# A change to a kernel

A Trainium2 kernel in raw Bass. Each change is traced through the code before it is run; then its result is given, and at the end why.

## The inputs

From the reference program:

~~~python
kernel_name = 'mk_adaln_ffn_d2_seqx_r2_a3fd0e'
~~~

The reference program's inputs, by name, type and shape:

~~~text
x: float32 [32, 128, 2048]
itok_B_3_7: int32 [32]
itok_B_0_7: int32 [32]
itok_B_2182_4065: int32 [32]
_lenS: int32 [32]
L0_cond_A: float32 [8, 2048, 16]
L0_cond_B: float32 [8, 16, 2048]
L0_ffn_up: float32 [16, 128, 512]
L0_ffn_down: float32 [16, 512, 128]
L0_ffn_perm: int32 [2048]
L1_cond_W_sess: float32 [8, 128, 256]
L1_cond_b_sess: float32 [8, 256]
L1_cond_W2: float32 [256, 128]
L1_cond_b2: float32 [128]
L1_ffn_qweight: int32 [2048, 1536]
L1_ffn_weight_scale: float32 [2048, 1]
L1_ffn_weight_zero_point: float32 [2048, 1]
L1_ffn_bias: float32 [2048]
~~~

## The kernel

This version passes the check below. Parts that the changes do not touch are left out, as marked.

~~~python
from contextlib import ExitStack
import numpy as np
import concourse.bass as bass
from concourse import mybir
F32 = mybir.dt.float32
F32R = mybir.dt.float32r
BF16 = mybir.dt.bfloat16
F16 = mybir.dt.float16
I32 = mybir.dt.int32
ALU = mybir.AluOpType
ACT = mybir.ActivationFunctionType
P = 128
B, C, D = 32, 128, 2048
NA, R = 8, 16
H, M = 16, 512
NS, HID = 8, 256
NK = D // P
GB = 4
GT = GB * C
NG = B // GB
HQ = 4
NQ = H // HQ
MT = M // P
KG = 7 * R
NIT = NQ * NG
STEPS = NIT * HQ
UNROLL = 8
LAST = STEPS // UNROLL
AHEAD = 2
KC = NK // HQ
CREDIT = 1
def earlier(i, k, lag):
    i2, k2 = i + (k - lag) // UNROLL, (k - lag) % UNROLL
    if isinstance(i, int) and not 0 <= i2 < LAST:
        return None
    return i2, k2
def step_loop(engine, body, tail):
    for k in range(UNROLL):
        body(0, k, k // HQ + AHEAD)
    with engine.Fori(1, (NG - AHEAD) // 2) as i:
        for k in range(UNROLL):
            body(i, k, 2 * i + (k // HQ + AHEAD))
    with engine.Fori((NG - AHEAD) // 2, LAST) as i:
        for k in range(UNROLL):
            body(i, k, None)
    for k in range(tail):
        body(LAST, k, None)
def stage0_order(chunk, select, weights):
    pairs = {2: (0, 1), 3: (2,), 4: (3, 4), 5: (5, 6), 6: (7,)}
    for n in range(AHEAD * HQ):
        chunk(n // HQ, n % HQ)
        for pair in pairs.get(n, ()):
            weights(pair)
        if n % HQ == HQ - 1:
            select(n // HQ)
def wait(engine, sem, count):
    if not (isinstance(count, int) and count <= 0):
        engine.wait_ge(sem, count)
def build(nc, xT, adown, bdown, up, down, w_sess, b_sess, w2, b2, qw, dense, perm, perm_row,
          adapter, session, chan_len, time_len, ident, expand, rows, out):
    with ExitStack() as top:
        def sem(name):
            return top.enter_context(nc.semaphore(name))
        def sb(ctx, name, shape, dt):
            return ctx.enter_context(nc.sbuf_tensor(name, shape, dt))
        g_dram = nc.dram_tensor("g_parts", [H, 3, R, NA, M], BF16).ap()
        bx_dram = nc.dram_tensor("bx_parts", [NG, P, GT], BF16).ap()
        ws_dram = nc.dram_tensor("ws_parts", [NS * C + 1, 2 * HID], F32).ap()
        y_dram = nc.dram_tensor("y_rows", [NIT, P, HQ, GT], F32).ap()
        x1_dram = nc.dram_tensor("x1_rows", [NG * D, GT], F32).ap()
        ident_sb = sb(top, "ident_sb", [P, P], F32)
        rows_sb = sb(top, "rows_sb", [P, 2], F32)
        perm_sb = sb(top, "perm_sb", [P, NK], I32)
        shift = sb(top, "shift", [P, NK], I32)
        ysum = sb(top, "ysum", [P, STEPS], F32)
        dense_sb = sb(top, "dense_sb", [P, 3, NK], F32)
        nzero = sb(top, "nzero", [P, NK], F32)
        st01 = ExitStack()
        x_idx = sb(st01, "x_idx", [P, NIT, HQ], I32)
        w_idx = sb(st01, "w_idx", [P, NIT, GB], I32)
        ad_v = sb(st01, "ad_v", [P, NIT + 1, GB], I32)
        time_f = sb(st01, "time_f", [P, B], F32)
        permrow_f = sb(st01, "permrow_f", [P, D], F16)
        bias_v = sb(st01, "bias_v", [P, 2, B], F32)
        b2_sb = sb(st01, "b2_sb", [P, 1], F32)
        w2h = sb(st01, "w2h", [P, 2, P], F32R)
        w2l = sb(st01, "w2l", [P, 2, P], F32R)
        dwt = sb(st01, "dwt", [P, HQ, 2, MT, P], F32R)
        gw = sb(st01, "gw", [P, HQ, NA, M], BF16)
        bxw = sb(st01, "bxw", [P, 2, GT], BF16)
        xt = sb(st01, "xt", [P, 2, HQ, GT], F32)
        psum = top.enter_context(nc.psum_tensor("psum", [P, 8, 512], F32))
        s_small = sem("small_loaded")
        s_tab = sem("tables_ready")
        s_perm = sem("perm_loaded")
        s_up = [sem(f"up_loaded{n}") for n in range(2)]
        s_bld = sem("b_loaded")
# ... lines 98 to 107 left out
        s_bxa = sem("bx_chunk_added")
        s_bxe = sem("bx_copied")
# ... lines 110 to 119 left out
        s_tot = sem("y_totals")
# ... lines 121 to 144 left out
        xch_ = sb(st1, "x1c_h", [P, 2, GB, HQ * P], F32R)
        xcl_ = sb(st1, "x1c_l", [P, 2, GB, HQ * P], F32R)
        ws = sb(st1, "ws", [P, 2, GB, 2, HID], F32R)
        raw = sb(st1, "act_raw", [P, 3, 2, 512], F32)
        ah = sb(st1, "act_h", [P, 2, 2, 2, 512], F32R)
        al = sb(st1, "act_l", [P, 2, 2, 2, 512], F32R)
        mh = sb(st1, "mixer_h", [P, 2, 512], F32R)
        ml = sb(st1, "mixer_l", [P, 2, 512], F32R)
        yb = sb(st1, "y_biased", [P, 512], F32)
        ym = sb(st1, "y_masked", [P, 512], F32)
        yt = sb(st1, "y_turned", [P, HQ, P], F32)
        sx_idx = sb(st1, "step_x_idx", [P, 2, HQ], I32)
        sw_idx = sb(st1, "step_w_idx", [P, 2, GB], I32)
        stb = ExitStack()
        bcol = sb(stb, "bcol", [P, NK, P], F32)
        xch = sb(stb, "xch", [P, 2, KC // 2, GT], F32)
        bx_sb = sb(stb, "bx_sb", [P, GT], F32)
        bxp = sb(stb, "bxp", [P, 3, GT], BF16)
        sel = sb(stb, "sel", [P, GB, P], F32)
        expand_sb = sb(stb, "expand_sb", [P, P], F32)
        amask = sb(stb, "amask", [P, B], F32)
        stb.close()
        stc = ExitStack()
        draw = sb(stc, "draw", [P, HQ, MT * P], F32)
        stc.close()
        std = ExitStack()
        qraw = sb(std, "qraw", [P, 2, D], I32)
        std.close()
        st1.close()
        st01.close()
        U = [psum[:, 0:2, :], psum[:, 2:4, :]]
        DN, TX, YP, TY = (psum[:, b, :] for b in range(4, 8))
        s_gld = [sem(f"g_loaded{n}") for n in range(HQ)]
        s_bld1 = [sem(f"bx_loaded{n}") for n in range(2)]
        s_wld = [sem(f"w_loaded{n}") for n in range(2)]
        s_dld = sem("down_parts_ready")
        s_xld = [sem(f"x_rows_loaded{n}") for n in range(2)]
        s_x1st = [sem(f"x1_rows_stored{n}") for n in range(2)]
# ... lines 183 to 186 left out
        s_gl = sem("gelu_done")
# ... lines 188 to 192 left out
        s_xl = sem("x1c_split")
        s_m1 = sem("mixer_product")
        s_gl1 = sem("mixer_gelu")
        s_gh1 = sem("mixer_high")
        s_gs1 = sem("mixer_split")
        s_m2 = sem("y_product")
        s_yb = sem("y_bias_added")
        s_ym = sem("y_mask_applied")
        s_ty = sem("y_turned_product")
        s_ye = sem("y_turned_copied")
        s_yst = sem("y_stored")
        st2 = ExitStack()
        q_sb = sb(st2, "q_sb", [P, NK, D], F32R)
        sum_sb = sb(st2, "sum_sb", [P, NG, GT], F32)
        yr = sb(st2, "yr", [P, 4, GT], F32)
        yh = sb(st2, "yh", [P, 4, GT], F32R)
        yl = sb(st2, "yl", [P, 4, GT], F32R)
        ones = sb(st2, "ones", [P, P], F32)
        sdiag = sb(st2, "sdiag", [P, 2, GB, P], F32)
        ytot = sb(st2, "ytot", [P, B], F32)
        dt_ = sb(st2, "dense_t", [P, 8, GT], F32)
        x1r = sb(st2, "x1r", [P, 4, GT], F32)
        st2.close()
        s_ph2 = sem("stage1_done")
        s_q = [sem(f"q_rows_loaded{n}") for n in range(2)]
        s_qb = sem("q_bits")
        s_qf = sem("q_ready")
        s_sd = sem("sum_diag")
        s_sm = sem("sum_product")
        s_se = sem("sum_copied")
        s_yld = [sem(f"y_loaded{n}") for n in range(4)]
        s_yh = sem("y_high")
        s_ysp = sem("y_split")
        s_yu = sem("y_used")
# ... lines 227 to 233 left out
        SMALL = 16 * 13
        def wait_y_used(eng, g, half, k):
            hh = 2 * g + half
            if k >= 4:
                wait(eng, s_yu, hh * (NK - 1) + k - 3)
            elif not (isinstance(hh, int) and hh == 0):
                if k < 3:
                    eng.wait_ge(s_yu, (hh - 1) * (NK - 1) + k + NK - 3)
                else:
                    eng.wait_ge(s_acc, hh * 8)
        def enter_stage1(eng):
            eng.wait_ge(s_ph1, 4)
        @block.sync
        def _(sp):
            sp.dma_start(perm_sb[:], perm[:]).then_inc(s_perm, 16)
            sp.dma_start(bcol[:], bdown.rearrange("(k p) r -> p k r", p=P)).then_inc(s_bld, 16)
            def load_chunk(g, c):
                for h in range(2):
                    row = g * D + (c * KC + h * (KC // 2)) * P
                    row = row if isinstance(row, int) else sp.snap(row)
                    wait(sp, s_xcu, 2 * (HQ * g + c) + h - 1)
                    sp.dma_start(xch[:, h, :, :],
                                 xT[bass.ds(row, KC // 2 * P), :].rearrange("(k p) t -> p k t", p=P)).then_inc(s_xc[h], 16)
            def load_up(n):
                wait(sp, s_gmm, n - 1)
                sp.dma_start(up_sb[:, n % 2, :, :].rearrange("p h m -> p (h m)"),
                             up[:, n * 2 * M:(n + 1) * 2 * M]).then_inc(s_up[n % 2], 16)
            def load_down(q, dst):
                sp.dma_start(dst[:].rearrange("p a m -> p (a m)"),
                             down[:, q * HQ * MT * P:(q + 1) * HQ * MT * P]).then_inc(s_draw, 16)
            for n in range(AHEAD * HQ):
                load_chunk(n // HQ, n % HQ)
# ... lines 266 to 271 left out
            def load_bx(g, par, free, stored):
                g = g if isinstance(g, int) else sp.snap(g)
                if not (isinstance(stored, int) and stored == 0):
                    wait(sp, s_bst1, stored)
                    sp.sem_inc(s_sp_seen, 1)
                wait(sp, s_u, free)
                sp.dma_start(bxw[:, par, :],
                             bx_dram[bass.ds(g, 1), :, :].rearrange("o p m -> (o p) m")).then_inc(s_bld1[par], 16)
            for q in range(NQ):
                for hq in range(HQ):
                    h = q * HQ + hq
                    wait(sp, s_u, 2 * (STEPS // NQ * q - HQ + 1 + hq) if q else 0)
                    if h % 2 == 0:
                        sp.wait_ge(s_gst[h // 2 % 2], 48 * (h // 4 + 1))
# ... lines 286 to 289 left out
                def iteration(j, par):
                    it = NG * q + 2 * j + par
                    ahead = q == 0 and not (isinstance(j, int) and j == NG // 2 - 1)
                    if ahead:
                        for c in range(HQ):
                            load_chunk(it + AHEAD, c)
                    if not (isinstance(j, int) and it == NIT - 1):
                        last = isinstance(j, int) and j == NG // 2 - 1 and par == 1
                        load_bx((2 * j + par + 1) % NG, 1 - par, 2 * HQ * it, 0 if q or last else 64 * it)
# ... lines 299 to 315 left out
            def load_half(g, half):
                for k in range(NK):
                    n = k % 4
                    it = g + NG * (k // HQ)
                    it = it if isinstance(it, int) else sp.snap(it)
                    wait(sp, s_ysp, (2 * g + half) * NK + k - 3)
                    sp.dma_start(yr[:, n, :],
                                 y_dram[bass.ds(it, 1), :, k % HQ, :].rearrange("o p t -> (o p) t")).then_inc(s_yld[n], 16)
                    if 6 <= k < 14 and not (isinstance(g, int) and g == 0 and half == 0):
                        load_x1(g, half, k - 6)
            def load_x1(g, half, n):
                row = g * D + (half - 1) * 8 * P + n * P
                row = row if isinstance(row, int) else sp.snap(row)
                if n == 0 and isinstance(g, int):
                    sp.wait_ge(s_qf, NK)
                wait(sp, s_o, (2 * g + half - 1) * 8 + n - 3)
                sp.dma_start(x1r[:, n % 4, :], x1_dram[bass.ds(row, P), :]).then_inc(s_x1l[n % 4], 16)
            load_half(0, 0)
            load_half(0, 1)
# ... lines 335 to 342 left out
        def _(pool):
            pool.wait_ge(s_perm, 16)
            for k in range(NK):
                nc.gpsimd.indirect_dma_start(
                    arow[:, k, :], None, adown[:],
                    bass.IndirectOffsetOnAxis(ap=perm_sb[:, k:k + 1], axis=0)).then_inc(s_apg, 16)
            pool.wait_ge(s_apg, 16 * NK)
            pool.wait_ge(s_tab, 1)
            def gather_x(it, par, n):
                nc.gpsimd.tensor_copy(sx_idx[:, par, :], x_idx[:, bass.ds(it, 1), :].rearrange("p o h -> p (o h)")).then_inc(s_idx, 1)
                pool.wait_ge(s_idx, n)
                pool.sem_inc(s_seen, 1)
                for hq in range(HQ):
                    nc.gpsimd.indirect_dma_start(
                        xt[:, par, hq, :], None, xT[:],
                        bass.IndirectOffsetOnAxis(ap=sx_idx[:, par, hq:hq + 1], axis=0)).then_inc(s_xld[par], 16)
            def gather_w(it, par, n):
                nc.gpsimd.tensor_copy(sw_idx[:, par, :], w_idx[:, bass.ds(it, 1), :].rearrange("p o h -> p (o h)")).then_inc(s_idx, 1)
                pool.wait_ge(s_idx, n)
                pool.sem_inc(s_seen, 1)
                for b in range(GB):
                    nc.gpsimd.indirect_dma_start(
                        ws[:, par, b, :, :].rearrange("p x h -> p (x h)").bitcast(F32), None, ws_dram[:],
                        bass.IndirectOffsetOnAxis(ap=sw_idx[:, par, b:b + 1], axis=0)).then_inc(s_wld[par], 16)
            def scatter_x1(it, par, hq):
                pool.wait_ge(s_x1, HQ * it + hq + 1)
                pool.sem_inc(s_seen, 1)
                nc.gpsimd.indirect_dma_start(
                    x1_dram[:], bass.IndirectOffsetOnAxis(ap=sx_idx[:, par, hq:hq + 1], axis=0),
                    xt[:, par, hq, :], None).then_inc(s_x1st[par], 16)
            pool.sem_inc(s_ph1, 1)
            gather_x(0, 0, 1)
# ... lines 375 to 378 left out
            def down_parts(q, hq):
                pool.wait_ge(s_draw, 16 * (q + 1))
                nc.gpsimd.tensor_copy(dwt[:, hq, 0, :, :].rearrange("p m d -> p (m d)"), draw[:, hq, :]).then_inc(s_dpart, 1)
                pool.wait_ge(s_dpart, (q - 1) * HQ + hq + 1)
                nc.gpsimd.tensor_tensor(dwt[:, hq, 1, :, :].rearrange("p m d -> p (m d)"), draw[:, hq, :],
                                        dwt[:, hq, 0, :, :].rearrange("p m d -> p (m d)").bitcast(F32),
                                        ALU.subtract).then_inc(s_dld, 1)
            def iteration(it, par, quad):
# ... lines 387 to 395 left out
                if not (isinstance(it, int) and it == NIT - 1):
                    wait(pool, s_m1, HQ * it)
                    pool.sem_inc(s_seen, 1)
                    gather_w(it + 1, 1 - par, 2 * it + 5 if not (isinstance(it, int) and it >= NIT - 2) else 2 * NIT)
            def store_bx(g):
                pool.wait_ge(s_bsp, g + 1)
                pool.sem_inc(s_seen, 1)
                for lo, part in ((0, 0), (32, 1), (64, 2), (96, 0)):
                    pool.dma_start(bx_dram[bass.ds(g, 1), lo:lo + 32, :].rearrange("o p t -> (o p) t"),
                                   bxp[lo:lo + 32, part, :]).then_inc(s_bst1, 16)
            def gather_q(k):
                nc.gpsimd.indirect_dma_start(
                    qraw[:, k % 2, :], None, qw[:],
                    bass.IndirectOffsetOnAxis(ap=perm_sb[:, k:k + 1], axis=0)).then_inc(s_q[k % 2], 16)
            for q in range(NQ):
                def pair(j):
                    for par in range(2):
                        it = NG * q + 2 * j + par
                        iteration(it, par, q if isinstance(j, int) and j == NG // 2 - 1 and par == 1 else None)
                        if q == 0 and not (isinstance(j, int) and j == NG // 2 - 1):
                            store_bx(it + AHEAD)
                pair(0)
                with pool.Fori(1, NG // 2 - 1) as j:
                    pair(j)
                if q == NQ - 1:
                    pool.wait_ge(s_dld, H)
                    gather_q(0)
                    gather_q(1)
                pair(NG // 2 - 1)
            for par in range(2):
                pool.wait_ge(s_x1st[par], 16 * HQ * NIT // 2)
            pool.sem_inc(s_ph2, 1)
            pool.wait_ge(s_ph2, 4)
            for k in range(2, NK):
                pool.wait_ge(s_qf, k - 1)
                gather_q(k)
            with pool.Fori(0, 2 * NG) as hh:
                for n in range(8):
                    row = pool.snap(hh * 8 * P + n * P)
                    pool.wait_ge(s_o, hh * 8 + n + 1)
                    pool.sem_inc(s_seen, 1)
                    pool.dma_start(out[bass.ds(row, P), :], dt_[:, n, :]).then_inc(s_os[n], 16)
        @block.tensor
        def _(pe):
            pe.wait_ge(s_bld, 16)
            def weights(g):
                par = g % 2
                pe.wait_ge(s_up[par], 16 * (g // 2 + 1))
                pe.wait_ge(s_acol, g + 1)
                wait(pe, s_gsp, g - 1)
                for n in range(2):
                    mm = nc.tensor.matmul(psum[:, 2 * par + n, :], acol[:, par, n, :], up_sb[:, par, n, :],
                                          start=True, stop=True)
                mm.then_inc(s_gmm, 1)
            def bx_chunk(g, c):
                n = HQ * g + c
                wait(pe, s_bxa, n)
                for k in range(KC):
                    h = k // (KC // 2)
                    if k % (KC // 2) == 0:
                        pe.wait_ge(s_xc[h], 16 * (n + 1))
                    mm = nc.tensor.matmul(TY, bcol[:, c * KC + k, :], xch[:, h, k % (KC // 2), :],
                                          start=(k == 0), stop=(k == KC - 1))
                    if k % (KC // 2) == KC // 2 - 1:
                        mm.then_inc(s_xcu, 1)
            def bx_select(g):
                pe.wait_ge(s_bxa, HQ * (g + 1))
                pe.wait_ge(s_sel, g + 1)
                if isinstance(g, int) and g < AHEAD:
                    wait(pe, s_bxe, g)
                for b in range(GB):
                    mm = nc.tensor.matmul(YP[:, b * C:(b + 1) * C], sel[:, b, :],
                                          bx_sb[:, b * C:(b + 1) * C], start=True, stop=True)
                mm.then_inc(s_bxs, 1)
            stage0_order(bx_chunk, bx_select, weights)
            pe.wait_ge(s_bxe, AHEAD)
            pe.wait_ge(s_gsp, H // 2)
            pe.sem_inc(s_ph1, 1)
# ... lines 474 to 476 left out
            chosen = [None] * GB
            def load_adapters(it, par):
                for b in range(GB):
                    pe.reg_load(regs[par][b], adapters[:, bass.ds(it * GB + b, 1)])
            def hidden(i, k, part):
                u = U[(k + part) % 2]
                for m in range(2):
                    for b in range(GB):
                        col = (2 * part + m) * P
                        g_tile = gw[0:KG, k % HQ, bass.ds(chosen[b], 1), col:col + P].rearrange("p o m -> p (o m)")
                        mm = nc.tensor.matmul(u[:, m, b * C:(b + 1) * C], g_tile,
                                              bxw[0:KG, k // HQ, b * C:(b + 1) * C], start=True, stop=True)
                mm.then_inc(s_u, 1)
            def step(i, k, group):
                s = UNROLL * i + k
                now, dn, tx = earlier(i, k, 0), earlier(i, k, 1), earlier(i, k, 2)
                m1, m2, ty = earlier(i, k, 6), earlier(i, k, 7), earlier(i, k, 8)
                if now:
                    if k % HQ == 0:
                        for b in range(GB):
                            chosen[b] = pe.snap(regs[k // HQ][b], min_val=0, max_val=NA - 1)
                        pe.wait_ge(s_bld1[k // HQ], 16 * (i + 1))
                    if k < HQ:
                        pe.wait_ge(s_gld[k], 64 * (i // (NG // 2) + 1))
                    wait(pe, s_gl, 2 * s)
                    hidden(i, k, 0)
                if tx:
                    j = UNROLL * tx[0] + tx[1]
                    pe.wait_ge(s_x1, j + 1)
                    wait(pe, s_xl, j)
                    for b in range(GB):
                        mm = nc.tensor.transpose(TX[:, b * C:(b + 1) * C],
                                                 xt[:, tx[1] // HQ, tx[1] % HQ, b * C:(b + 1) * C], ident_sb[:])
                    mm.then_inc(s_tx, 1)
                if now:
                    if earlier(i, k, 7):
                        pe.wait_ge(s_gl1, s - 6)
                    hidden(i, k, 1)
                if group is not None:
                    if ty:
                        wait(pe, s_ye, UNROLL * ty[0] + ty[1] + CREDIT)
                    bx_chunk(group, k % HQ)
                if dn:
# ... lines 520 to 524 left out
                    if not tx:
                        wait(pe, s_x1, j)
                    n = 0
                    for m in range(MT):
                        for w, a in ((0, ah), (1, ah), (0, al)):
                            mm = nc.tensor.matmul(DN, dwt[:, hq, w, m, :], a[:, dn[1] % 2, m // 2, m % 2, :],
                                                  start=(n == 0), stop=(n == 3 * MT - 1))
                            n += 1
                    mm.then_inc(s_dn, 1)
                if ty:
                    v = UNROLL * ty[0] + ty[1]
                    pe.wait_ge(s_ym, v + 1)
                    if group is None:
                        wait(pe, s_ye, v + CREDIT)
                    else:
                        pe.wait_ge(s_bxa, HQ * group + k % HQ + 1)
                    for t in range(HQ):
                        mm = nc.tensor.transpose(TY[:, t * P:(t + 1) * P], ym[:, t * P:(t + 1) * P], ident_sb[:])
                    mm.then_inc(s_ty, 1)
                if group is not None and k % HQ == HQ - 1:
                    bx_select(group)
                if now and k % HQ == HQ // 2:
                    load_adapters(2 * i + (k // HQ + 1), 1 - k // HQ)
                if m1:
                    v = UNROLL * m1[0] + m1[1]
                    par, b = m1[1] // GB, m1[1] % GB
                    if b == 0:
                        pe.wait_ge(s_wld[par], 16 * GB * (m1[0] + 1))
                        pe.wait_ge(s_xl, v + GB)
                    if now:
                        pe.wait_ge(s_gl, 2 * s + 1)
                    else:
                        pe.wait_ge(s_gl, 2 * STEPS)
                        pe.wait_ge(s_gl1, v - 1)
                    u = U[k % 2]
                    for x in range(2):
                        n = 0
                        for w, a in ((0, xch_), (1, xch_), (0, xcl_)):
                            mm = nc.tensor.matmul(u[:, x, :], ws[:, par, b, w, x * P:(x + 1) * P],
                                                  a[:, par, b, :], start=(n == 0), stop=(n == 2))
                            n += 1
                    mm.then_inc(s_m1, 1)
                if m2:
                    v = UNROLL * m2[0] + m2[1]
                    pe.wait_ge(s_gs1, v + 1)
                    if not ty:
                        wait(pe, s_yb, v)
                    if group is not None and k % HQ == HQ - 1:
                        pe.wait_ge(s_bxe, group + 1)
                    n = 0
                    for x in range(2):
                        for w, a in ((w2h, mh), (w2l, mh), (w2h, ml)):
                            mm = nc.tensor.matmul(YP, w[:, x, :], a[:, x, :],
                                                  start=(n == 0), stop=(n == 5))
                            n += 1
                    mm.then_inc(s_m2, 1)
            pe.sem_inc(s_m2, CREDIT)
            load_adapters(0, 0)
            step_loop(pe, step, 8)
            pe.sem_inc(s_ph2, 1)
            pe.wait_ge(s_ph2, 4)
            for g in range(NG):
                pe.wait_ge(s_sd, g + 2)
                nc.tensor.matmul(psum[:, g, :], ones[:], sdiag[:, g % 2, :, :].rearrange("p b t -> p (b t)"),
                                 start=True, stop=True).then_inc(s_sm, 1)
            def dense_group(g):
                for half in range(2):
                    for k in range(NK):
                        pe.wait_ge(s_qf, k + 1)
                        pe.wait_ge(s_ysp, g * 2 * NK + half * NK + k + 1)
                        for n in range(8):
                            if k == 0:
                                if half == 0 and isinstance(g, int):
                                    pe.wait_ge(s_se, n + 1)
                                else:
                                    pe.wait_ge(s_t, g * NK + half * 8 + n - 7)
# ... lines 601 to 605 left out
                            if k == NK - 1:
                                mm.then_inc(s_acc, 1)
                            elif n == 7:
                                mm.then_inc(s_yu, 1)
            dense_group(0)
            with pe.Fori(1, NG) as g:
                dense_group(g)
        @block.scalar
        def _(act):
# ... lines 615 to 622 left out
            def prepare(g):
                par = g % 2
                act.wait_ge(s_gmm, g + 1)
                wait(act, s_gst[par], 48 * (g // 2))
                nc.scalar.activation(gpart[:, par, 0, :, :], psum[:, 2 * par:2 * par + 2, :], ACT.Copy).then_inc(s_ghi, 1)
                act.wait_ge(s_gsp, g + 1)
                for part in range(3):
                    act.dma_start(g_dram[2 * g:2 * g + 2, part, :, :, :].rearrange("h r a m -> (r a) h m"),
                                  gpart[:, par, part, :, :]).then_inc(s_gst[par], 16)
            def bx_copy(g):
                act.wait_ge(s_bxs, g + 1)
                nc.scalar.activation(bx_sb[:], YP, ACT.Copy).then_inc(s_bxe, 1)
            def chunk(g, c):
                if (g, c) == (0, 1):
                    act.wait_ge(s_draw, 16)
                    nc.scalar.activation(dwt[:, :, 0, :, :].rearrange("p h m d -> p h (m d)"), draw0[:],
                                         ACT.Copy).then_inc(s_dhi, 1)
                if (g, c) == (1, 1):
                    act.wait_ge(s_wsp, 1)
                    act.dma_start(ws_dram[0:NS * C, :].rearrange("(s c) h -> c s h", c=C),
                                  wsp[:].rearrange("p s x h -> p s (x h)").bitcast(F32)).then_inc(s_wst, 16)
                    act.dma_start(ws_dram[NS * C:NS * C + 1, :], zrow[:]).then_inc(s_wst, 16)
            def select(g):
                bx_copy(g)
                act.wait_ge(s_bsp, g + 1)
                for lo, part in ((0, 0), (32, 1), (64, 2), (96, 0)):
                    act.dma_start(bx_dram[g, lo:lo + 32, :], bxp[lo:lo + 32, part, :]).then_inc(s_bst, 16)
# ... lines 650 to 656 left out
            def gelu(i, k, part):
                s = UNROLL * i + k
                wait(act, s_dn, s - 1)
                nc.scalar.activation(ah[:, k % 2, part, :, :], U[(k + part) % 2], ACT.Gelu)
                wait(act, s_gs, 2 * s - 1 + part)
                nc.scalar.activation(raw[:, part, :, :], U[(k + part) % 2], ACT.Gelu).then_inc(s_gl, 1)
            def step(i, k, group):
                s = UNROLL * i + k
# ... lines 665 to 669 left out
                if tx:
                    j = UNROLL * tx[0] + tx[1]
                    act.wait_ge(s_tx, j + 1)
                    if tx[1] % HQ == 0:
                        wait(act, s_m1, j - HQ)
                    dst = xch_[:, tx[1] // HQ, :, tx[1] % HQ * P:(tx[1] % HQ + 1) * P]
                    nc.scalar.activation(dst, TX.rearrange("p (b t) -> p b t", b=GB), ACT.Copy).then_inc(s_xh, 1)
                if now:
                    act.wait_ge(s_u, 2 * s + 2)
                    gelu(i, k, 1)
                if ty:
                    v = UNROLL * ty[0] + ty[1]
                    act.wait_ge(s_ty, v + 1)
                    wait(act, s_yst, 16 * v + CREDIT)
                    nc.scalar.activation(yt[:].rearrange("p a b -> p (a b)"), TY, ACT.Copy).then_inc(s_ye, 1)
                if group is not None and k % HQ == HQ - 1:
                    bx_copy(group)
                if m1:
                    v = UNROLL * m1[0] + m1[1]
                    act.wait_ge(s_m1, v + 1)
                    wait(act, s_gs1, v)
                    b = UNROLL * (m1[0] % (NG // 2)) + m1[1]
                    for x in range(2):
                        a = nc.scalar.activation(raw[:, 2, x, :], U[k % 2][:, x, :], ACT.Gelu,
                                                 bias=bias_v[:, x, bass.ds(b, 1)])
                    a.then_inc(s_gl1, 1)
                if ty:
                    act.wait_ge(s_ye, UNROLL * ty[0] + ty[1] + 1 + CREDIT)
                    y_dst = y_dram[bass.ds(2 * ty[0] + ty[1] // GB, 1), :, :, ty[1] % GB * C:(ty[1] % GB + 1) * C]
                    act.dma_start(y_dst.rearrange("o p k t -> (o p) k t"), yt[:]).then_inc(s_yst, 16)
                if m2:
                    v = UNROLL * m2[0] + m2[1]
                    act.wait_ge(s_m2, v + 1 + CREDIT)
                    wait(act, s_ym, v)
                    nc.scalar.activation(yb[:], YP, ACT.Identity, bias=b2_sb[:, 0:1]).then_inc(s_yb, 1)
            act.sem_inc(s_ye, CREDIT)
            act.sem_inc(s_yst, CREDIT)
            step_loop(act, step, 8)
            act.wait_ge(s_yst, 16 * STEPS + CREDIT)
            act.sem_inc(s_ph2, 1)
            act.wait_ge(s_ph2, 4)
            for bank in range(NG):
                act.wait_ge(s_sm, bank + 1)
                nc.scalar.activation(sum_sb[:, bank, :], psum[:, bank, :], ACT.Copy).then_inc(s_se, 1)
            def unpack(k):
                act.wait_ge(s_qb, k + 1)
                nc.scalar.activation(q_sb[:, k, :], qraw[:, k % 2, :], ACT.Copy).then_inc(s_qf, 1)
            def y_high(g, half, k):
                act.wait_ge(s_yld[k % 4], 16 * (8 * g + 4 * half + k // 4 + 1))
                wait_y_used(act, g, half, k)
                nc.scalar.activation(yh[:, k % 4, :], yr[:, k % 4, :], ACT.Copy).then_inc(s_yh, 1)
            def scale(g, half):
                for n in range(8):
                    nn = 8 * (1 - half) + n
                    act.wait_ge(s_t, (2 * g + half - 1) * 8 + n + 1)
                    nc.scalar.activation(dt_[:, n, :], dt_[:, n, :], ACT.Identity, bias=dense_sb[:, 2, nn:nn + 1],
                                         scale=dense_sb[:, 0, nn:nn + 1]).then_inc(s_du, 1)
            def half_group(g, half):
                for k in range(3):
                    y_high(g, half, k)
                scale(g, half)
                for k in range(3, NK):
                    y_high(g, half, k)
            unpack(0)
            for k in range(NK):
                if k + 1 < NK:
                    unpack(k + 1)
                y_high(0, 0, k)
            half_group(0, 1)
            with act.Fori(1, NG) as g:
                half_group(g, 0)
                half_group(g, 1)
            scale(NG, 0)
        @block.vector
        def _(dve):
            done = 0
            def own(instruction):
                nonlocal done
                done += 1
                instruction.then_inc(s_dv, 1)
            def after_own():
                dve.wait_ge(s_dv, done)
# ... lines 752 to 790 left out
            def prepare(g):
# ... lines 792 to 798 left out
                dve.wait_ge(s_ghi, g + 1)
                v.tensor_tensor(grest[:], psum[:, 2 * par:2 * par + 2, :], part[:, 0, :, :], ALU.subtract).then_inc(s_dv, 1)
                dve.wait_ge(s_dv, done + 2 * g + 1)
                v.tensor_copy(part[:, 1, :, :], grest[:]).then_inc(s_dv, 1)
# ... lines 803 to 833 left out
            def chunk(g, c):
                bx_add(g, c)
                if (g, c) == (0, 1):
                    tables()
                if (g, c) == (0, 3):
                    dve.wait_ge(s_dhi, 1)
                    v.tensor_tensor(dwt[:, :, 1, :, :].rearrange("p h m d -> p h (m d)"), draw0[:],
                                    dwt[:, :, 0, :, :].rearrange("p h m d -> p h (m d)").bitcast(F32),
                                    ALU.subtract).then_inc(s_dld, 1)
                    dve.sem_inc(s_dld, HQ - 1)
# ... lines 844 to 848 left out
            def low(par, slot, done_sem):
                v.tensor_tensor(al[:, par, slot, :, :], raw[:, slot, :, :],
                                ah[:, par, slot, :, :].bitcast(F32), ALU.subtract).then_inc(done_sem, 1)
            def step(i, k, group):
                s = UNROLL * i + k
                now, dn, tx = earlier(i, k, 0), earlier(i, k, 1), earlier(i, k, 2)
                m2, ym_item = earlier(i, k, 7), earlier(i, k, 8)
                if ym_item:
                    v3 = UNROLL * ym_item[0] + ym_item[1]
                    dve.wait_ge(s_yb, v3 + 1)
                    wait(dve, s_ty, v3)
                    b = UNROLL * (ym_item[0] % (NG // 2)) + ym_item[1]
                    v.scalar_tensor_tensor(ym[:], permrow_f[:, bass.ds(ym_item[0] // (NG // 2) * HQ * P, HQ * P)],
                                           time_f[:, bass.ds(b, 1)], yb[:], ALU.is_lt, ALU.mult,
                                           accum_out=ysum[:, bass.ds(v3, 1)]).then_inc(s_ym, 1)
                if m2:
                    v2 = UNROLL * m2[0] + m2[1]
                    dve.wait_ge(s_gl1, v2 + 1)
                    wait(dve, s_m2, v2 + CREDIT)
                    v.tensor_copy(mh[:], raw[:, 2, :, :]).then_inc(s_gh1, 1)
                    dve.wait_ge(s_gh1, v2 + 1)
                    v.tensor_tensor(ml[:], raw[:, 2, :, :], mh[:].bitcast(F32), ALU.subtract).then_inc(s_gs1, 1)
                if now:
                    dve.wait_ge(s_gl, 2 * s + 1)
                    wait(dve, s_dn, s - 1)
                    low(k % 2, 0, s_gs)
                if tx:
# ... lines 876 to 879 left out
                    v.tensor_tensor(xcl_[:, par, :, cols], TX.rearrange("p (b t) -> p b t", b=GB),
                                    xch_[:, par, :, cols].bitcast(F32), ALU.subtract).then_inc(s_xl, 1)
                if group is not None:
                    bx_add(group, k % HQ)
# ... lines 884 to 889 left out
                if now:
                    dve.wait_ge(s_gl, 2 * s + 2)
                    low(k % 2, 1, s_gs)
                if group is not None and k % HQ == HQ - 1:
                    bx_parts(group)
            step_loop(dve, step, 8)
            for watched, count in ((s_x1, STEPS), (s_ym, STEPS), (s_xl, STEPS), (s_gs1, STEPS)):
                dve.wait_ge(watched, count)
            dve.sem_inc(s_ph2, 1)
            def bits(k):
                dve.wait_ge(s_q[k % 2], 16 * (k // 2 + 1))
                v.tensor_scalar(qraw[:, k % 2, :], qraw[:, k % 2, :], shift[:, k:k + 1], 63,
                                ALU.logical_shift_right, ALU.bitwise_and).then_inc(s_qb, 1)
            bits(0)
            bits(1)
            dve.wait_ge(s_ph2, 4)
            v.memset(ones[:], 1.0).then_inc(s_sd, 1)
            n_tot = 0
            ys = ysum[:].rearrange("p (q b) -> p q b", b=B)
            for a, b in ((ys[:, 0, :], ys[:, 1, :]), (ytot[:], ys[:, 2, :]), (ytot[:], ys[:, 3, :])):
                v.tensor_tensor(ytot[:], a, b, ALU.add).then_inc(s_tot, 1)
                n_tot += 1
                dve.wait_ge(s_tot, n_tot)
            for g in range(NG):
                wait(dve, s_sm, g - 1)
                for b in range(GB):
                    a = v.tensor_scalar(sdiag[:, g % 2, b, :], ident_sb[:], ytot[:, g * GB + b:g * GB + b + 1], None, ALU.mult)
                a.then_inc(s_sd, 1)
            def y_low(g, half, k):
                dve.wait_ge(s_yh, (2 * g + half) * NK + k + 1)
                v.tensor_tensor(yl[:, k % 4, :], yr[:, k % 4, :], yh[:, k % 4, :].bitcast(F32),
                                ALU.subtract).then_inc(s_ysp, 1)
            def zero_point(g, half):
                last_g = g - 1 if half == 0 else g
                for n in range(8):
                    nn = 8 * (1 - half) + n
                    dve.wait_ge(s_acc, (2 * g + half - 1) * 8 + n + 1)
                    wait(dve, s_os[n], 16 * (2 * g + half - 1))
                    v.scalar_tensor_tensor(dt_[:, n, :], sum_sb[:, bass.ds(last_g, 1), :].rearrange("p o t -> p (o t)"),
                                           nzero[:, nn:nn + 1], psum[:, n, :], ALU.mult, ALU.add).then_inc(s_t, 1)
            def add_x1(g, half, n):
                e = (2 * g + half - 1) * 8 + n
                dve.wait_ge(s_du, e + 1)
                dve.wait_ge(s_x1l[n % 4], 16 * (2 * (2 * g + half - 1) + n // 4 + 1))
                v.tensor_tensor(dt_[:, n, :], dt_[:, n, :], x1r[:, n % 4, :], ALU.add).then_inc(s_o, 1)
            def half_group(g, half):
                for k in range(3):
                    y_low(g, half, k)
                zero_point(g, half)
                for k in range(3, NK):
                    y_low(g, half, k)
                    if 5 <= k < 13:
                        add_x1(g, half, k - 5)
            for k in range(NK):
                if 2 <= k + 1 < NK:
                    bits(k + 1)
                y_low(0, 0, k)
            half_group(0, 1)
            with dve.Fori(1, NG) as g:
                half_group(g, 0)
                half_group(g, 1)
            zero_point(NG, 0)
            for n in range(8):
                add_x1(NG, 0, n)
def kernel(x, itok_B_3_7, itok_B_0_7, itok_B_2182_4065, _lenS, L0_cond_A, L0_cond_B, L0_ffn_up, L0_ffn_down,
# ... lines 955 to 958 left out
    def spread(a):
        a = np.asarray(a)
        return np.ascontiguousarray(np.broadcast_to(a[None, :], (P, a.shape[0])))
    def columns(a):
        return np.asarray(a).reshape(NK, P).T
# ... lines 964 to 991 left out
    args = {name: nc.dram_tensor(name, a.shape, mybir.dt.from_np(a.dtype), kind="ExternalInput").ap()
            for name, a in arrays.items()}
    out = nc.dram_tensor("out", [NG * D, GT], F32, kind="ExternalOutput").ap()
# ... lines 995 to 998 left out
~~~

## The check

Each version is built for the chip and then run in the instruction-level simulator with its race detector on. The run must end, and the outputs must be finite and agree with the reference within bounds. A version can fail by a data race, a semaphore race, a deadlock, NaN or inf, wrong values, a read of memory that it has not written, or a refusal by the build. The simulator fills memory that was never written with NaN and refuses most reads of bytes that still belong to an earlier tile. The race detector takes semaphore waits and drains, with what follows from them, as order. Queue order serves between TensorE's matmuls and transposes, except in the row-tile case below; on another engine it does not order a compute instruction's write after an earlier compute instruction's read, whatever the distance. It also counts as data races, when nothing orders them, two engines on one PSUM bank and 32-partition quadrant, reads included; two matmuls from different row tiles of one tiling mode into one bank and quadrant; and two Pool instructions in which different Q7 cores both read or both write the same 16 partitions, the cores being counted from each operand's start partition. A wait on an engine's compute instruction covers its earlier compute instructions. Most reads of SBUF or PSUM bytes last written under another tensor's name are refused, padding included.

## Change 1, to the kernel above

~~~diff
--- before.py
+++ after.py
@@ -75,6 +75,8 @@
         ysum = sb(top, "ysum", [P, STEPS], F32)
         dense_sb = sb(top, "dense_sb", [P, 3, NK], F32)
         nzero = sb(top, "nzero", [P, NK], F32)
+        ones = sb(top, "ones", [P, P], F32)
+        ytot = sb(top, "ytot", [P, B], F32)
         st01 = ExitStack()
         x_idx = sb(st01, "x_idx", [P, NIT, HQ], I32)
         w_idx = sb(st01, "w_idx", [P, NIT, GB], I32)
@@ -85,7 +87,6 @@
         b2_sb = sb(st01, "b2_sb", [P, 1], F32)
         w2h = sb(st01, "w2h", [P, 2, P], F32R)
         w2l = sb(st01, "w2l", [P, 2, P], F32R)
-        dwt = sb(st01, "dwt", [P, HQ, 2, MT, P], F32R)
         gw = sb(st01, "gw", [P, HQ, NA, M], BF16)
         bxw = sb(st01, "bxw", [P, 2, GT], BF16)
         xt = sb(st01, "xt", [P, 2, HQ, GT], F32)
@@ -155,6 +156,8 @@
         yt = sb(st1, "y_turned", [P, HQ, P], F32)
         sx_idx = sb(st1, "step_x_idx", [P, 2, HQ], I32)
         sw_idx = sb(st1, "step_w_idx", [P, 2, GB], I32)
+        std = ExitStack()
+        dwt = sb(std, "dwt", [P, HQ, 2, MT, P], F32R)
         stb = ExitStack()
         bcol = sb(stb, "bcol", [P, NK, P], F32)
         xch = sb(stb, "xch", [P, 2, KC // 2, GT], F32)
@@ -167,9 +170,13 @@
         stc = ExitStack()
         draw = sb(stc, "draw", [P, HQ, MT * P], F32)
         stc.close()
-        std = ExitStack()
-        qraw = sb(std, "qraw", [P, 2, D], I32)
+        stq = ExitStack()
+        qraw = [sb(stq, f"qraw{n}", [P, D], I32) for n in range(2)]
+        stq.close()
         std.close()
+        sb(stq, "under_qraw2", [P, (2 * HQ * MT * P - D)], F32)
+        qraw.append(sb(stq, "qraw2", [P, D], I32))
+        stq.close()
         st1.close()
         st01.close()
         U = [psum[:, 0:2, :], psum[:, 2:4, :]]
@@ -207,14 +214,12 @@
         yr = sb(st2, "yr", [P, 4, GT], F32)
         yh = sb(st2, "yh", [P, 4, GT], F32R)
         yl = sb(st2, "yl", [P, 4, GT], F32R)
-        ones = sb(st2, "ones", [P, P], F32)
         sdiag = sb(st2, "sdiag", [P, 2, GB, P], F32)
-        ytot = sb(st2, "ytot", [P, B], F32)
         dt_ = sb(st2, "dense_t", [P, 8, GT], F32)
         x1r = sb(st2, "x1r", [P, 4, GT], F32)
         st2.close()
         s_ph2 = sem("stage1_done")
-        s_q = [sem(f"q_rows_loaded{n}") for n in range(2)]
+        s_q = [sem(f"q_rows_loaded{n}") for n in range(3)]
         s_qb = sem("q_bits")
         s_qf = sem("q_ready")
         s_sd = sem("sum_diag")
@@ -405,8 +410,8 @@
                                    bxp[lo:lo + 32, part, :]).then_inc(s_bst1, 16)
             def gather_q(k):
                 nc.gpsimd.indirect_dma_start(
-                    qraw[:, k % 2, :], None, qw[:],
-                    bass.IndirectOffsetOnAxis(ap=perm_sb[:, k:k + 1], axis=0)).then_inc(s_q[k % 2], 16)
+                    qraw[k % 3][:], None, qw[:],
+                    bass.IndirectOffsetOnAxis(ap=perm_sb[:, k:k + 1], axis=0)).then_inc(s_q[k % 3], 16)
             for q in range(NQ):
                 def pair(j):
                     for par in range(2):
@@ -422,12 +427,13 @@
                     gather_q(0)
                     gather_q(1)
                 pair(NG // 2 - 1)
+            gather_q(2)
             for par in range(2):
                 pool.wait_ge(s_x1st[par], 16 * HQ * NIT // 2)
             pool.sem_inc(s_ph2, 1)
             pool.wait_ge(s_ph2, 4)
-            for k in range(2, NK):
-                pool.wait_ge(s_qf, k - 1)
+            for k in range(3, NK):
+                pool.wait_ge(s_qf, k - 2)
                 gather_q(k)
             with pool.Fori(0, 2 * NG) as hh:
                 for n in range(8):
@@ -491,6 +497,49 @@
                 s = UNROLL * i + k
                 now, dn, tx = earlier(i, k, 0), earlier(i, k, 1), earlier(i, k, 2)
                 m1, m2, ty = earlier(i, k, 6), earlier(i, k, 7), earlier(i, k, 8)
+                def turn_y():
+                    v = UNROLL * ty[0] + ty[1]
+                    pe.wait_ge(s_ym, v + 1)
+                    if group is None:
+                        wait(pe, s_ye, v + CREDIT)
+                    else:
+                        pe.wait_ge(s_bxa, HQ * group + k % HQ + 1)
+                    for t in range(HQ):
+                        mm = nc.tensor.transpose(TY[:, t * P:(t + 1) * P], ym[:, t * P:(t + 1) * P], ident_sb[:])
+                    mm.then_inc(s_ty, 1)
+                def mixer_hidden():
+                    v = UNROLL * m1[0] + m1[1]
+                    par, b = m1[1] // GB, m1[1] % GB
+                    if b == 0:
+                        pe.wait_ge(s_wld[par], 16 * GB * (m1[0] + 1))
+                        pe.wait_ge(s_xl, v + GB)
+                    if now:
+                        pe.wait_ge(s_gl, 2 * s + 1)
+                    else:
+                        pe.wait_ge(s_gl, 2 * STEPS)
+                        pe.wait_ge(s_gl1, v - 1)
+                    u = U[k % 2]
+                    for x in range(2):
+                        n = 0
+                        for w, a in ((0, xch_), (1, xch_), (0, xcl_)):
+                            mm = nc.tensor.matmul(u[:, x, :], ws[:, par, b, w, x * P:(x + 1) * P],
+                                                  a[:, par, b, :], start=(n == 0), stop=(n == 2))
+                            n += 1
+                    mm.then_inc(s_m1, 1)
+                def mixer_out():
+                    v = UNROLL * m2[0] + m2[1]
+                    pe.wait_ge(s_gs1, v + 1)
+                    if not (ty and now):
+                        wait(pe, s_yb, v)
+                    if group is not None and k % HQ == HQ - 1:
+                        pe.wait_ge(s_bxe, group + 1)
+                    n = 0
+                    for x in range(2):
+                        for w, a in ((w2h, mh), (w2l, mh), (w2h, ml)):
+                            mm = nc.tensor.matmul(YP, w[:, x, :], a[:, x, :],
+                                                  start=(n == 0), stop=(n == 5))
+                            n += 1
+                    mm.then_inc(s_m2, 1)
                 if now:
                     if k % HQ == 0:
                         for b in range(GB):
@@ -531,53 +580,23 @@
                                                   start=(n == 0), stop=(n == 3 * MT - 1))
                             n += 1
                     mm.then_inc(s_dn, 1)
-                if ty:
-                    v = UNROLL * ty[0] + ty[1]
-                    pe.wait_ge(s_ym, v + 1)
-                    if group is None:
-                        wait(pe, s_ye, v + CREDIT)
-                    else:
-                        pe.wait_ge(s_bxa, HQ * group + k % HQ + 1)
-                    for t in range(HQ):
-                        mm = nc.tensor.transpose(TY[:, t * P:(t + 1) * P], ym[:, t * P:(t + 1) * P], ident_sb[:])
-                    mm.then_inc(s_ty, 1)
-                if group is not None and k % HQ == HQ - 1:
-                    bx_select(group)
-                if now and k % HQ == HQ // 2:
-                    load_adapters(2 * i + (k // HQ + 1), 1 - k // HQ)
-                if m1:
-                    v = UNROLL * m1[0] + m1[1]
-                    par, b = m1[1] // GB, m1[1] % GB
-                    if b == 0:
-                        pe.wait_ge(s_wld[par], 16 * GB * (m1[0] + 1))
-                        pe.wait_ge(s_xl, v + GB)
-                    if now:
-                        pe.wait_ge(s_gl, 2 * s + 1)
-                    else:
-                        pe.wait_ge(s_gl, 2 * STEPS)
-                        pe.wait_ge(s_gl1, v - 1)
-                    u = U[k % 2]
-                    for x in range(2):
-                        n = 0
-                        for w, a in ((0, xch_), (1, xch_), (0, xcl_)):
-                            mm = nc.tensor.matmul(u[:, x, :], ws[:, par, b, w, x * P:(x + 1) * P],
-                                                  a[:, par, b, :], start=(n == 0), stop=(n == 2))
-                            n += 1
-                    mm.then_inc(s_m1, 1)
-                if m2:
-                    v = UNROLL * m2[0] + m2[1]
-                    pe.wait_ge(s_gs1, v + 1)
-                    if not ty:
-                        wait(pe, s_yb, v)
+                if now:
+                    if ty:
+                        turn_y()
                     if group is not None and k % HQ == HQ - 1:
-                        pe.wait_ge(s_bxe, group + 1)
-                    n = 0
-                    for x in range(2):
-                        for w, a in ((w2h, mh), (w2l, mh), (w2h, ml)):
-                            mm = nc.tensor.matmul(YP, w[:, x, :], a[:, x, :],
-                                                  start=(n == 0), stop=(n == 5))
-                            n += 1
-                    mm.then_inc(s_m2, 1)
+                        bx_select(group)
+                    if k % HQ == HQ // 2:
+                        load_adapters(2 * i + (k // HQ + 1), 1 - k // HQ)
+                    if m1:
+                        mixer_hidden()
+                    if m2:
+                        mixer_out()
+                else:
+                    if m2:
+                        mixer_out()
+                    turn_y()
+                    if m1:
+                        mixer_hidden()
             pe.sem_inc(s_m2, CREDIT)
             load_adapters(0, 0)
             step_loop(pe, step, 8)
@@ -677,6 +696,11 @@
                 if now:
                     act.wait_ge(s_u, 2 * s + 2)
                     gelu(i, k, 1)
+                if m2 and not now:
+                    v = UNROLL * m2[0] + m2[1]
+                    act.wait_ge(s_m2, v + 1 + CREDIT)
+                    wait(act, s_ym, v)
+                    nc.scalar.activation(yb[:], YP, ACT.Identity, bias=b2_sb[:, 0:1]).then_inc(s_yb, 1)
                 if ty:
                     v = UNROLL * ty[0] + ty[1]
                     act.wait_ge(s_ty, v + 1)
@@ -697,7 +721,7 @@
                     act.wait_ge(s_ye, UNROLL * ty[0] + ty[1] + 1 + CREDIT)
                     y_dst = y_dram[bass.ds(2 * ty[0] + ty[1] // GB, 1), :, :, ty[1] % GB * C:(ty[1] % GB + 1) * C]
                     act.dma_start(y_dst.rearrange("o p k t -> (o p) k t"), yt[:]).then_inc(s_yst, 16)
-                if m2:
+                if m2 and now:
                     v = UNROLL * m2[0] + m2[1]
                     act.wait_ge(s_m2, v + 1 + CREDIT)
                     wait(act, s_ym, v)
@@ -708,12 +732,9 @@
             act.wait_ge(s_yst, 16 * STEPS + CREDIT)
             act.sem_inc(s_ph2, 1)
             act.wait_ge(s_ph2, 4)
-            for bank in range(NG):
-                act.wait_ge(s_sm, bank + 1)
-                nc.scalar.activation(sum_sb[:, bank, :], psum[:, bank, :], ACT.Copy).then_inc(s_se, 1)
             def unpack(k):
                 act.wait_ge(s_qb, k + 1)
-                nc.scalar.activation(q_sb[:, k, :], qraw[:, k % 2, :], ACT.Copy).then_inc(s_qf, 1)
+                nc.scalar.activation(q_sb[:, k, :], qraw[k % 3][:], ACT.Copy).then_inc(s_qf, 1)
             def y_high(g, half, k):
                 act.wait_ge(s_yld[k % 4], 16 * (8 * g + 4 * half + k // 4 + 1))
                 wait_y_used(act, g, half, k)
@@ -731,8 +752,12 @@
                 for k in range(3, NK):
                     y_high(g, half, k)
             unpack(0)
+            unpack(1)
+            for bank in range(NG):
+                act.wait_ge(s_sm, bank + 1)
+                nc.scalar.activation(sum_sb[:, bank, :], psum[:, bank, :], ACT.Copy).then_inc(s_se, 1)
             for k in range(NK):
-                if k + 1 < NK:
+                if 2 <= k + 1 < NK:
                     unpack(k + 1)
                 y_high(0, 0, k)
             half_group(0, 1)
@@ -897,11 +922,11 @@
                 dve.wait_ge(watched, count)
             dve.sem_inc(s_ph2, 1)
             def bits(k):
-                dve.wait_ge(s_q[k % 2], 16 * (k // 2 + 1))
-                v.tensor_scalar(qraw[:, k % 2, :], qraw[:, k % 2, :], shift[:, k:k + 1], 63,
+                dve.wait_ge(s_q[k % 3], 16 * (k // 3 + 1))
+                v.tensor_scalar(qraw[k % 3][:], qraw[k % 3][:], shift[:, k:k + 1], 63,
                                 ALU.logical_shift_right, ALU.bitwise_and).then_inc(s_qb, 1)
-            bits(0)
-            bits(1)
+            for k in range(3):
+                bits(k)
             dve.wait_ge(s_ph2, 4)
             v.memset(ones[:], 1.0).then_inc(s_sd, 1)
             n_tot = 0
@@ -941,8 +966,8 @@
                     if 5 <= k < 13:
                         add_x1(g, half, k - 5)
             for k in range(NK):
-                if 2 <= k + 1 < NK:
-                    bits(k + 1)
+                if 3 <= k + 2 < NK:
+                    bits(k + 2)
                 y_low(0, 0, k)
             half_group(0, 1)
             with dve.Fori(1, NG) as g:
~~~

### Trace

1. Hunks, in order.
 - `ones` and `ytot` move from `st2` to `top` (+512 B and +128 B per partition).
 - `dwt` (16384 B) leaves `st01` and goes into a new stack `std`, after `step_w_idx` and under `stb`/`stc`.
 - `qraw` becomes three tensors. Two sit above `dwt`; `qraw2` sits above a filler at the base of the closed `std`.
 - `st2` loses `ones` and `ytot`.
 - `s_q` grows to three semaphores.
 - Pool: `gather_q` uses `k % 3`, `gather_q(2)` follows the last pair, and the later waits become `s_qf >= k - 2`.
 - PE: three blocks become functions. The tail (`now` is None) runs `mixer_out`, `turn_y`, `mixer_hidden`.
 - ACT: in the tail `yb` is written before the `ty` copy. `unpack(0)` and `unpack(1)` precede the bank copies to `sum_sb`.
 - DVE: `bits` runs three ahead.

2. Space. Raw bytes at the stage 1 peak:
 - `top`: 1416 + 640 = 2056.
 - `st01` without `dwt`: 512+512+528+128+4096+256+4+1024+1024+32768+2048+16384 = 59284.
 - `st1`: 3·16384 + 12288 + 2·16384 + 2·4096 + 3·2048 + 64 = 108608.
 - `dwt`: 16384. `stb`: 8192+8192+2048+3072+2048+512+128 = 24192.

 The total is 210524. Rounding to 32 B adds 24 (`rows_sb`), 16 (`ad_v`) and 28 (`b2_sb`), giving 210592. The Trainium skill's SBUF page gives about 208 KiB usable, so about 2,200 B remain. Stage 0 tensors lie in left-out lines 121 to 144. `st2` ends 200704 B above `top`, which is below that peak.

3. Does `dwt`, written in stage 0 by ACT and DVE, now lie on a stage 0 tensor? Relative to the base of `st1`, it starts where `bcol` started. `bcol` and `xch`, which together filled the 16384 B from there, are loaded by SP and read by `bx_chunk` throughout stage 0, so those bytes were already exclusive during stage 0. `stb` only moves 16 KiB higher on that base. The stage 0 list itself is left out, and nothing printed contradicts this.

4. Where do the three `qraw` tensors lie relative to `st2`? Let T be the end of `top`.
 - With 32 B rounding, `dwt` starts at T + 59328 + 108608 = T+167936.
 - `qraw0` is T+184320 to 192512, and `qraw1` runs on to 200704.
 - The filler is 2·4·4·128 − 2048 = 2048 words, so `qraw2` is T+176128 to 184320.
 - `st2`: `q_sb` to 131072, `sum_sb` to 147456, `yr`/`yh`/`yl` to 172032, `sdiag` to 176128, `dt_` to 192512, `x1r` to 200704.

 So `qraw2` and `qraw0` coincide with `dt_`, and `qraw1` with `x1r`. `sdiag` ends exactly where `qraw2` begins. Packing at 4 B would overlap them by 44 B, which would put DVE's `sdiag` writes against ACT's `unpack(2)`. The exact fit of all three tensors points to 32 B rounding, which is also the natural reason for moving `ones` and `ytot` out.

5. Is `dt_` or `x1r` touched too early? `zero_point(0, 1)` waits `s_acc >= 1`. That comes from the PE matmul at k = 15, after `s_qf >= 16`, so all 16 unpacks have read. `load_x1` waits `s_qf, NK`. Both are written before they are read under their new names.

6. Does `gather_q(2)` overwrite `dwt` entries hq 2 and 3 while PE still reads them? The gather follows all `pair` calls. The body of `iteration` is partly left out. However, Pool's next lines wait for every scatter (`16 * HQ * NIT // 2` on each parity), so all scatters are issued before it. The last one waits `s_x1 >= HQ * it + hq + 1` = 128. x1 row 127 needs the down product of step 127, which is PE's last read of `dwt`. The DVE line raising `s_x1` is left out. PE's own pacing before overwriting DN, `pe.wait_ge(s_x1, j + 1)` in the `tx` branch, fits its following `s_dn`. Pool's own writes of `dwt` were closed by `s_dld >= H` (4 + 12 = 16). `stb` lies above `dwt`, so it is not under `qraw2`.

7. `qraw0` lies on `bcol`/`draw` and `qraw1` on `xch`. Both gathers are still issued after `s_dld >= H`, at the last pair of q = 3. `draw` has been read by then. The `bx_chunk` reads ended in q = 0, upstream of the q = 1 to 3 work.

8. `s_q` counts. `bits(k)` waits `16 * (k // 3 + 1)`: k = 2 needs 16 on semaphore 2, k = 3 needs 32 on semaphore 0, k = 15 needs 96. `gather_q(3)` waits `s_qf >= 1`, meaning `unpack(0)` is done and hence `bits(0)` has passed its wait. A semaphore never has two gathers in flight.

9. Can the stage 2 start deadlock?
 - DVE's `bits(0..2)` depend on gathers issued before Pool's `s_ph2` wait, and DVE has already raised `s_ph2`.
 - ACT does `unpack(0)` and `unpack(1)` on `s_qb >= 1, 2`, then the bank copies on `s_sm`, which PE raises from DVE's `sdiag`. None of these waits on `s_yh`.
 - ACT k = 1: `unpack(2)` needs `s_qb >= 3`, already reached.
 - DVE k = 1: `bits(3)` needs gather 3, which needs `unpack(0)`.
 - In general `bits(k+2)` at DVE trip k needs `unpack(k-1)`, which is ACT trip k−2 and needs `bits(k-1)` at DVE trip k−3. `y_high(k)` needs `s_yu >= k-3`, which is PE trip k−4.
 - The last is DVE k = 13, `bits(15)`. ACT k = 14 does `unpack(15)`.

 Every edge goes to an earlier trip.

10. Are the sum banks still safe? Dense matmuls at k = 0 wait `s_se, n + 1`, so they follow ACT's copy of each bank. DVE reads `sum_sb` after `s_acc`, which descends from that. `ones` and `ytot` are written by DVE's memset and adds before any use, and `top` shares no bytes.

11. PE outside the tail: the order remains `turn_y`, `bx_select`, `load_adapters`, `mixer_hidden`, `mixer_out`. `not (ty and now)` equals the old `not ty` whenever `now` holds.

12. Tail, s = 128 (k = 0).
 - PE `mixer_out` v = 121 waits `s_gs1 >= 122` and `s_yb >= 121`; the latter comes from ACT at step 127, so YP has been read.
 - DVE first does `ym` 120 (`s_yb >= 121`, `s_ty >= 120`), then mixer part 121 (`s_gl1 >= 122`, from ACT step 127).
 - ACT then waits `s_m2 >= 123` and `s_ym >= 121` before writing `yb` 121, so item 120 has been read from `yb`.
 - PE `turn_y` 120 waits `s_ym >= 121` and `s_ye >= 121`. ACT copies TY on `s_ty >= 121`.
 - `mixer_hidden` 122 waits `s_gl >= 256` and `s_gl1 >= 121`, so the earlier uses of the same U pair are read. ACT then waits `s_m1 >= 123`.

13. Middle and last tail trips.
 - s = 129: DVE `ym` 121 needs `s_yb >= 122` and `s_ty >= 121`, both from trip 128.
 - k = 2: v = 124 has b = 0 and needs `s_xl >= 128`, reached at k = 1.
 - k = 6: `m1` is None and `m2` is 127.
 - k = 7: only `turn_y` 127 remains. `ty` is always set in the tail, so the unguarded call is sound.

 `mh`/`ml` reuse is held by DVE's `s_m2, v2 + CREDIT`, and `ym` reuse by `s_ty, v3`. No wait formerly supplied by order is lost: `mixer_out` now waits on `s_yb` itself.

14. Build legality. An `ExitStack` can be entered again after `close()`, and the closes nest last in, first out. Operand dtypes and shapes are unchanged: a full [128, 2048] I32 source for `unpack`, and the same indirect gather form.

15. Weighing. No cycle, uncounted wait or early overwrite was found. The riskiest new access is `gather_q(2)` writing over `dwt`, closed by `pool.wait_ge(s_x1, HQ * it + hq + 1)` at 128. Next is the abutment of `sdiag` and `qraw2`, which rests on 32 B rounding. A pass is the likely outcome.

Verdict before the run: it passes the check (chance of passing: 86 in 100).

### Result

The version passed the check.

## Why change 1 passed

A near version failed with a data race:

~~~text
RaceCondition: Single-core race (core 0)
WRITE(ytot) without proper synchronization with prior op WRITE(qraw2) which is DVE instruction #1085, but this WRITE is only synchronized with DVE instructions through #1082.
Prior Instruction I-11586 : DVE TensorScalarPtr wait:S[q_rows_loaded2]>=16 out=[dt.int32@qraw2_set:[[2048, 128], [1, 2048]]] in=[dt.int32@qraw2_set:[[2048, 128], [1, 2048]], dt.int32@shift_set+2:[[16, 128], [1, 1]], 63] op0=AluOpType.logical_shift_right reverse0=False op1=AluOpType.bitwise_and reverse1=False apply_transpose=False is_tensor_scalar_addr=False is_scalar_tensor_tensor=False is_tensor_tensor_scan=False negate_second_output=False  update:S[q_bits]++1
[cut]
~~~

From that version to this one:

~~~diff
--- before.py
+++ after.py
@@ -76,4 +76,6 @@
         dense_sb = sb(top, "dense_sb", [P, 3, NK], F32)
         nzero = sb(top, "nzero", [P, NK], F32)
+        ones = sb(top, "ones", [P, P], F32)
+        ytot = sb(top, "ytot", [P, B], F32)
         st01 = ExitStack()
         x_idx = sb(st01, "x_idx", [P, NIT, HQ], I32)
@@ -213,7 +215,5 @@
         yh = sb(st2, "yh", [P, 4, GT], F32R)
         yl = sb(st2, "yl", [P, 4, GT], F32R)
-        ones = sb(st2, "ones", [P, P], F32)
         sdiag = sb(st2, "sdiag", [P, 2, GB, P], F32)
-        ytot = sb(st2, "ytot", [P, B], F32)
         dt_ = sb(st2, "dense_t", [P, 8, GT], F32)
         x1r = sb(st2, "x1r", [P, 4, GT], F32)
~~~

The tightest place is the byte layout at the start of stage 2. `bits(2)` leaves its result in `qraw2` before `dve.wait_ge(s_ph2, 4)`. ACT reads it with `unpack(2)` only after the bank copies. So nothing that DVE writes in between may share those bytes.

With 32 B rounding, `qraw2` covers 176128 to 184320 above the end of `top`. In this version `q_sb`, `sum_sb`, `yr`, `yh`, `yl` and `sdiag` end exactly at 176128. `dt_` and `x1r`, which lie over the `qraw` tensors, are first written after `s_acc` or `s_qf, NK`, when all 16 unpacks have read.

The near version kept `ones` and `ytot` in `st2`. By the same sum, `ones` pushes `sdiag` to 172544–176640 and `ytot` falls at 176640–176768, inside `qraw2`. The message names that pair: WRITE(ytot) against the DVE `TensorScalarPtr` that writes `qraw2`. Two DVE writes need a semaphore wait or a drain between them to count as ordered: the check takes those as order, and queue order does not serve between two compute instructions on DVE. A wait alone would not have saved the data, because `ytot` would still replace bits that `unpack(2)` has not read.

`ytot = sb(top, "ytot", [P, B], F32)`, with `ones` beside it, removes both overlaps. The chip was not run.

The trace in hindsight. The forecast was right. Step 4 decided it: it placed `qraw2` at 176128 and found that `sdiag` ends there, and it saw why `ones` and `ytot` had moved. Step 5 closes the later writers of those bytes, and steps 8 and 9 close the semaphore counts and the cycle.

No step misled the forecast, but the last sentence of step 9 is too wide: DVE's `y_low` waits for ACT's `y_high` of the same trip, and PE waits for that `y_low`. Those edges close no cycle, because `y_high(k)` itself needs only earlier trips of DVE and PE. The 32 B rounding in steps 2 and 4 was partly a guess; the clean run speaks against the 44 B overlap of `sdiag` with `qraw2` that 4 B packing would give. Step 3 rested on the left-out stage 0 tensors, and step 6 on left-out parts of `iteration` and the line raising `s_x1`; the simulator reported no race there.

To carry over. When a buffer is kept alive across a phase change inside reused SBUF, add up both layouts in bytes and check every tensor of the next phase that is written before the old buffer's last read, small scratch tensors included.
